# A change to a kernel

A Trainium2 kernel in raw Bass. Each change is traced through the code before it is run; then its result is given, and at the end why.

## The inputs

From the reference program:

~~~python
kernel_name = 'mk_rec_standalone_d1_rec_r8_d56f49'
~~~

The reference program's inputs, by name, type and shape:

~~~text
r_feature_vals: float32 [1024, 39]
r_feature_ids: int32 [1024, 39]
L0_rec_emb: float32 [125000, 16]
L0_rec_bias_emb: float32 [125000, 1]
L0_rec_cin_W0: float32 [200, 1521]
L0_rec_cin_b0: float32 [200]
L0_rec_cin_W1: float32 [200, 3900]
L0_rec_cin_b1: float32 [200]
L0_rec_cin_W2: float32 [200, 3900]
L0_rec_cin_b2: float32 [200]
L0_rec_dnn_W0: float32 [400, 624]
L0_rec_dnn_b0: float32 [400]
L0_rec_dnn_W1: float32 [400, 400]
L0_rec_dnn_b1: float32 [400]
L0_rec_fc_W: float32 [1, 800]
L0_rec_fc_b: float32 [1]
~~~

## The kernel

This version passes the check below.

~~~python
from contextlib import ExitStack
import concourse.bass as bass
from concourse import mybir
P = 128
BATCH = 1024
FIELDS = 39
DIM = 16
VOCAB = 125000
EMB_COLS = DIM + 1
OUTS = 200
HID = 100
DNN = 400
TILES = BATCH // P
CHUNKS = TILES * DIM
SHIFTS = FIELDS // 2 + 1
PAIRS = SHIFTS * FIELDS
X_ROW = FIELDS + SHIFTS - 1
K_LAYER = [PAIRS, HID * FIELDS, HID * FIELDS]
KT = [-(-(k + 1) // P) for k in K_LAYER]
KT_ALL = sum(KT)
COL0 = [P * sum(KT[:n]) for n in range(3)]
QUARTER = 32
H_QUARTER = HID // 4
Q_COLS = QUARTER * KT[1]
GROUP = 4
GROUPS = [-(-k // GROUP) for k in KT]
RING = 4
PIECES = [1, 4, 4]
HSPLIT = [-(-(2 * GROUP * QUARTER * j) // FIELDS) for j in range(4)] + [H_QUARTER]
WHOLE = [None, 6, 3]
assert 4 * Q_COLS == P * KT[1] == P * KT[2] and H_QUARTER * FIELDS < Q_COLS
DENSE_K = [FIELDS * DIM, DNN]
ROWS = [[P] * k for k in KT] + [[min(P, k - t) for t in range(0, k, P)] for k in DENSE_K]
SIZE = [GROUP, GROUP, GROUP, 2, GROUP]
GROUPS += [-(-len(ROWS[job]) // SIZE[job]) for job in (3, 4)]
FIRST, SECOND = 3, 4
DKT = len(ROWS[FIRST]) + len(ROWS[SECOND])
STAGE = 1000
STAGES = 8
F32 = mybir.dt.float32
F32R = mybir.dt.float32r
I32 = mybir.dt.int32
ALU = mybir.AluOpType
ACT = mybir.ActivationFunctionType
AX_X = mybir.AxisListType.X
SPLIT_GROUPS = [GROUPS[0], GROUPS[1] - 1, GROUPS[2] - 1]
STEP = sum(SPLIT_GROUPS)
LAST = CHUNKS - 1
DENSE_STEP = GROUPS[FIRST] + GROUPS[SECOND]
CIN_GROUPS = STEP * CHUNKS
assert STEP % RING == 0 and DENSE_STEP % RING == 0
def first_group(i):
    return 2 * SPLIT_GROUPS[0] + SPLIT_GROUPS[1] + STEP * (i - 1)
def dense_group(i):
    return CIN_GROUPS + GROUPS[FIRST] + DENSE_STEP * (i - 1)
SLOT = first_group(1) % RING
DENSE_SLOT = dense_group(1) % RING
def groups_of(job, c):
    return [(job, c, q) for q in range(GROUPS[job])]
def whole(job, q):
    return job in (1, 2) and q == WHOLE[job]
def splits_in(groups):
    return sum(1 for job, c, q in groups if not whole(job, q))
def step_groups(i):
    l0, l1 = groups_of(0, i + 1), groups_of(1, i)
    return l0[:1] + l1[:3] + l0[1:] + l1[3:] + groups_of(2, i - 1)
L0_DONE = 4
L1_DONE = 9
def dense_groups(i):
    return groups_of(FIRST, i) + groups_of(SECOND, i - 1)
def group_tiles(job, q):
    return range(SIZE[job] * q, min(SIZE[job] * (q + 1), len(ROWS[job])))
def group_parts(job, q):
    parts = []
    for t in group_tiles(job, q):
        at = (t % SIZE[job]) * P
        if parts and parts[-1][0] == ROWS[job][t]:
            parts[-1] = (parts[-1][0], slice(parts[-1][1].start, at + P))
        else:
            parts.append((ROWS[job][t], slice(at, at + P)))
    return parts
def weights_at(layer, t):
    before = sum(KT[n] - (GROUP if WHOLE[n] is not None else 0) for n in range(layer))
    skipped = WHOLE[layer] is not None and t >= GROUP * (WHOLE[layer] + 1)
    return (before + t - (GROUP if skipped else 0)) * 2 * OUTS
def start_groups():
    return groups_of(0, 0) + groups_of(0, 1) + groups_of(1, 0)
def is_first(c):
    return isinstance(c, int) and c == 0
def tail_groups():
    return groups_of(1, LAST) + groups_of(2, LAST - 1) + groups_of(2, LAST) + groups_of(FIRST, 0) + dense_groups(1)
def rec_kernel(nc, x_store, vals, ids, table, w0_ab, w0_ba, w1, w2, d0, d0_b, d1, d1_b, fc_w, fc_b, out):
    with ExitStack() as ctx:
        def sb(name, shape, dt):
            return ctx.enter_context(nc.sbuf_tensor(name, shape, dt))
        def sem(name):
            return ctx.enter_context(nc.semaphore(name))
        W = sb("W", [P, weights_at(2, KT[2])], F32R)
        w_whole = sb("w_whole", [P, 2, GROUP, OUTS], F32)
        x_whole = sb("x_whole", [P, 2, GROUP * P], F32)
        prods = sb("prods", [P, KT_ALL * P], F32)
        xhi = sb("xhi", [P, RING, GROUP * P], F32R)
        xlo = sb("xlo", [P, RING, GROUP * P], F32R)
        xin = sb("xin", [P, 2 * DIM * X_ROW], F32)
        xq = sb("xq", [P, 2, 4, DIM * FIELDS], F32)
        raw = sb("raw", [P, FIELDS * EMB_COLS], F32)
        val = sb("val", [P, TILES * FIELDS], F32)
        idi = sb("idi", [P, TILES * FIELDS], I32)
        idf = sb("idf", [P, TILES * FIELDS], F32)
        neg = sb("neg", [P, TILES * FIELDS], F32)
        idx = sb("idx", [P, FIELDS], I32)
        fbias = sb("fbias", [P, TILES * FIELDS], F32)
        ident = sb("ident", [P, P], F32)
        fcw = sb("fcw", [P, 2 * OUTS + DNN], F32)
        fcb = sb("fcb", [P, 1], F32)
        acc_lo = sb("acc_lo", [P, 3, OUTS], F32)
        acc_sum = sb("acc_sum", [P, 3, OUTS], F32)
        hq = [sb("h1q", [P, 4, H_QUARTER], F32), sb("h2q", [P, 4, H_QUARTER], F32)]
        spent = sb("spent", [P, 3, OUTS], F32)
        part = sb("part", [P, 3 * CHUNKS], F32)
        dense_part = sb("dense_part", [P, TILES], F32)
        sums = sb("sums", [P, 4 * TILES], F32)
        total = sb("total", [P, 3 * TILES], F32)
        score = sb("score", [P, TILES], F32)
        n0, n1 = len(ROWS[FIRST]) * DNN, len(ROWS[SECOND]) * DNN
        raw_d0 = prods[:, 0:n0].rearrange("p (k o) -> p k o", o=DNN)
        raw_d1 = prods[:, n0:n0 + n1].rearrange("p (k o) -> p k o", o=DNN)
        dense_bias = prods[:, n0 + n1:n0 + n1 + 2 * DNN]
        dense_w = W[:, 0:DKT * 2 * DNN].rearrange("p (k two o) -> p k two o", two=2, o=DNN)
        assert n0 + n1 + 2 * DNN <= COL0[2] and DKT * 2 * DNN <= weights_at(2, 0)
        dense_x = raw[:, 0:DENSE_K[0]]
        at = COL0[2]
        dense_sum = [prods[:, at:at + DNN], prods[:, at + DNN:at + 2 * DNN]]
        dense_h = prods[:, at + 2 * DNN:at + 3 * DNN]
        dense_spent = prods[:, at + 3 * DNN:at + 4 * DNN]
        def quartered_products(layer):
            return prods[:, COL0[layer]:COL0[layer] + 4 * Q_COLS].rearrange("p (q c) -> p q c", q=4)
        turn = [ctx.enter_context(nc.psum_tensor(f"turn{r}", [P, GROUP * P], F32)) for r in range(RING)]
        acc = [ctx.enter_context(nc.psum_tensor(f"acc{n}", [P, 512], F32)) for n in range(3)]
        s_small = sem("small_loaded")
        s_wwhole = sem("whole_weights_loaded")
        s_fc = sem("fc_loaded")
        s_stage = [sem(f"staged{n}") for n in range(STAGES)]
        s_wsum = sem("w0_summed")
        s_whi = sem("weights_high")
        s_wlo = sem("weights_low")
        s_pad = sem("pads_set")
        s_ident = sem("ident_set")
        s_ids = sem("ids_step")
        s_mark = sem("pool_waited")
        s_idx = sem("idx_copied")
        s_gather = sem("rows_gathered")
        s_xin = sem("inputs_scaled")
        s_xstore = sem("inputs_stored")
        s_xq = sem("inputs_quartered")
        s_prod = [sem(f"products{n}") for n in range(3)]
        s_turn = [sem(f"turned{n}") for n in range(5)]
        s_xhi = sem("x_high")
        s_xlo = sem("x_low")
        s_mm = sem("split_group_multiplied")
        s_mmw = [None, sem("whole_group1_multiplied"), sem("whole_group2_multiplied")]
        s_acclo = [sem(f"acc_low_copied{n}") for n in range(3)]
        s_acc = [sem(f"acc_summed{n}") for n in range(5)]
        s_hq = [sem("h1_quartered"), sem("h2_quartered")]
        s_dot = [sem(f"fc_dotted{n}") for n in range(3)]
        s_draw = sem("dense_raw_loaded")
        s_dwhi = sem("dense_weights_high")
        s_dwlo = sem("dense_weights_low")
        s_dx = sem("dense_x_copied")
        s_dh = sem("dense_hidden")
        s_ddot = sem("dense_dotted")
        s_fin = sem("final_step")
        s_out = sem("output_stored")
        block = ctx.enter_context(nc.Block())
        per = STAGE // OUTS
        pieces = []
        for layer, src in ((0, w0_ab), (1, w1), (2, w2)):
            for t0, t1 in ([(0, KT[0])] if layer == 0 else
                           [(0, GROUP * WHOLE[layer]), (GROUP * (WHOLE[layer] + 1), KT[layer])]):
                for t in range(t0, t1, per):
                    n = min(per, t1 - t)
                    pieces.append((src, t, weights_at(layer, t), n, "first" if layer == 0 else "whole"))
                    if layer == 0:
                        pieces.append((w0_ba, t, weights_at(layer, t), n, "second"))
        splits = [i for i, p in enumerate(pieces) if p[4] != "first"]
        def staged(i):
            return prods[:, STAGE * (i % STAGES):STAGE * (i % STAGES) + pieces[i][3] * OUTS]
        def splits_before_reuse(i):
            old = i - STAGES + (pieces[i - STAGES][4] == "first")
            return sum(1 for k in splits if k <= old)
        def split_source(i):
            return staged(i - 1 if pieces[i][4] == "second" else i).rearrange("p (k o) -> p k o", o=OUTS)
        def weight_half(i, half):
            _, _, at, n, _ = pieces[i]
            return W[:, at:at + n * 2 * OUTS].rearrange("p (k two o) -> p k two o", two=2, o=OUTS)[:, :, half, :]
        @block.sync
        def _(sp):
            sp.dma_start(idi[:], ids.rearrange("(p t) m -> p (t m)", p=P)).then_inc(s_small, 16)
            sp.dma_start(val[:], vals.rearrange("(p t) m -> p (t m)", p=P)).then_inc(s_small, 16)
            for i, (src, t, at, n, kind) in enumerate(pieces):
                if i >= STAGES:
                    sp.wait_ge(s_wlo, splits_before_reuse(i))
                sp.dma_start(staged(i).rearrange("p (k o) -> p k o", k=n),
                             src[:, t:t + n, :]).then_inc(s_stage[i % STAGES], 16)
            for n, src in ((1, w1), (2, w2)):
                sp.dma_start(w_whole[:, n - 1, :, :],
                             src[:, GROUP * WHOLE[n]:GROUP * (WHOLE[n] + 1), :]).then_inc(s_wwhole, 16)
            sp.dma_start(fcw[:], fc_w.partition_broadcast(P)).then_inc(s_fc, 16)
            sp.dma_start(fcb[:], fc_b.partition_broadcast(P)).then_inc(s_fc, 16)
            def quarter_inputs(tile, reuse):
                sp.wait_ge(s_xin, 3 * tile + 3)
                if reuse:
                    sp.wait_ge(s_prod[2], (tile - 1) * (PIECES[2] * DIM))
                sp.dma_start(x_store[bass.ds(tile * P, P), :].rearrange("p (d m) -> p d m", m=FIELDS),
                             xin[:, bass.ds((tile % 2) * (DIM * X_ROW), DIM * X_ROW)].rearrange(
                                 "p (d x) -> p d x", x=X_ROW)[:, :, 0:FIELDS]).then_inc(s_xstore, 16)
                sp.wait_ge(s_xstore, 16 * tile + 16)
                for i in range(4):
                    sp.dma_start(xq[QUARTER * i:QUARTER * (i + 1), bass.ds(tile % 2, 1), :, :].squeeze(1),
                                 x_store[bass.ds(tile * P, P), :].rearrange(
                                     "(q s) x -> s q x", q=4)).then_inc(s_xq, 16)
            quarter_inputs(0, False)
            quarter_inputs(1, False)
            with sp.Fori(2, TILES) as tile:
                quarter_inputs(tile, True)
            sp.wait_ge(s_turn[0], GROUPS[0] * CHUNKS)
            sp.wait_ge(s_turn[1], GROUPS[1] * CHUNKS)
            sp.dma_start(raw_d0, d0).then_inc(s_draw, 16)
            sp.dma_start(raw_d1, d1).then_inc(s_draw, 16)
            sp.dma_start(dense_bias[:, 0:DNN], d0_b.partition_broadcast(P)).then_inc(s_draw, 16)
            sp.dma_start(dense_bias[:, DNN:2 * DNN], d1_b.partition_broadcast(P)).then_inc(s_draw, 16)
            def load_dense(tile):
                sp.dma_start(dense_x, x_store[bass.ds(tile * P, P), :]).then_inc(s_dx, 16)
            load_dense(0)
            with sp.Fori(1, TILES) as tile:
                sp.wait_ge(s_turn[FIRST], GROUPS[FIRST] * tile)
                load_dense(tile)
            sp.wait_ge(s_fin, 6)
            sp.dma_start(out.rearrange("(p t) -> p t", p=P), score[:]).then_inc(s_out, 16)
            sp.wait_ge(s_out, 16)
        @block.gpsimd
        def _(pool):
            def waited():
                pool.sem_inc(s_mark, 1)
            def copy_idx(tile):
                nc.gpsimd.tensor_copy(idx[:], idi[:, bass.ds(tile * FIELDS, FIELDS)]).then_inc(s_idx, 1)
                pool.wait_ge(s_idx, tile + 1)
                waited()
            def gather(m):
                nc.gpsimd.indirect_dma_start(
                    out=raw[:, m * EMB_COLS:(m + 1) * EMB_COLS], out_offset=None, in_=table,
                    in_offset=bass.IndirectOffsetOnAxis(ap=idx[:, m:m + 1], axis=0)).then_inc(s_gather, 16)
            def scale(tile):
                pool.wait_ge(s_gather, tile * (16 * FIELDS) + 16 * FIELDS)
                waited()
                rows = raw[:].rearrange("p (m d) -> p d m", d=EMB_COLS)
                v = val[:, bass.ds(tile * FIELDS, FIELDS)]
                x = xin[:, bass.ds((tile % 2) * (DIM * X_ROW), DIM * X_ROW)].rearrange("p (d x) -> p d x", x=X_ROW)
                more = X_ROW - FIELDS
                nc.gpsimd.tensor_tensor(x[:, :, 0:FIELDS], rows[:, 0:DIM, :],
                                        v.unsqueeze(1).broadcast_to([P, DIM, FIELDS]), ALU.mult).then_inc(s_xin, 1)
                nc.gpsimd.tensor_tensor(x[:, :, FIELDS:X_ROW], rows[:, 0:DIM, 0:more],
                                        v[:, 0:more].unsqueeze(1).broadcast_to([P, DIM, more]),
                                        ALU.mult).then_inc(s_xin, 1)
                nc.gpsimd.tensor_tensor(fbias[:, bass.ds(tile * FIELDS, FIELDS)], rows[:, DIM, :], v,
                                        ALU.mult).then_inc(s_xin, 1)
                pool.wait_ge(s_xin, 3 * tile + 3)
                waited()
            def product0(c, tile, d, reuse):
                if reuse:
                    pool.wait_ge(s_turn[0], GROUPS[0] * c)
                    waited()
                x = xin[:, bass.ds((tile % 2) * (DIM * X_ROW) + d * X_ROW, X_ROW)]
                wrapped = bass.AP(tensor=x.tensor, offset=x.offset, ap=[list(x.ap[0]), [1, SHIFTS], [1, FIELDS]])
                nc.gpsimd.tensor_tensor(
                    prods[:, 0:PAIRS].rearrange("p (s a) -> p s a", a=FIELDS),
                    x[:, 0:FIELDS].unsqueeze(1).broadcast_to([P, SHIFTS, FIELDS]), wrapped,
                    ALU.mult).then_inc(s_prod[0], 1)
            def product(layer, c, tile, d, reuse):
                pool.wait_ge(s_hq[layer - 1], 4 * c + 4)
                waited()
                out = quartered_products(layer)
                x = xq[:].rearrange("p t q x -> p (t q) x")
                x = x[:, bass.ds((tile % 2) * 4, 4), bass.ds(d * FIELDS, FIELDS)]
                for j in range(PIECES[layer]):
                    a, b = HSPLIT[j], HSPLIT[j + 1]
                    if reuse:
                        last = min(2 * j + 3, GROUPS[layer])
                        pool.wait_ge(s_turn[layer], GROUPS[layer] * (c - 1) + last)
                        waited()
                    nc.gpsimd.tensor_tensor(
                        out[:, :, a * FIELDS:b * FIELDS].rearrange("p q (h m) -> p q h m", m=FIELDS),
                        hq[layer - 1][:, :, a:b].unsqueeze(3).broadcast_to([P, 4, b - a, FIELDS]),
                        x.unsqueeze(2).broadcast_to([P, 4, b - a, FIELDS]), ALU.mult).then_inc(s_prod[layer], 1)
            def step(k, m):
                def chunk(m):
                    return k * DIM + m, k + m // DIM, m % DIM
                product0(*chunk(m + 1), True)
                product(1, *chunk(m), True)
                product(2, *chunk(m - 1), True)
            SCALE_AT = 12
            nc.gpsimd.memset(ident[:], 0.0).then_inc(s_ident, 1)
            pool.wait_ge(s_ident, 1)
            nc.gpsimd.affine_select(out=ident[:], in_=ident[:], compare_op=ALU.not_equal, fill=1.0, base=0,
                                    pattern=[[-1, P]], channel_multiplier=1).then_inc(s_ident, 1)
            pool.wait_ge(s_ids, 4)
            copy_idx(0)
            for m in range(FIELDS):
                gather(m)
            pool.wait_ge(s_small, 32)
            scale(0)
            pool.wait_ge(s_pad, 1)
            product0(0, 0, 0, False)
            product0(1, 0, 1, True)
            pool.wait_ge(s_xq, 64)
            product(1, 0, 0, 0, False)
            product0(2, 0, 2, True)
            product(1, 1, 0, 1, True)
            product(2, 0, 0, 0, False)
            with pool.Fori(0, TILES - 1) as k:
                copy_idx(k + 1)
                for j in range(DIM):
                    for m in range(FIELDS):
                        if m * SCALE_AT // FIELDS == j:
                            gather(m)
                    if j == SCALE_AT:
                        pool.wait_ge(s_xq, 64 * k + 64)
                        scale(k + 1)
                    if j == 14:
                        pool.wait_ge(s_xq, 64 * k + 128)
                    step(k, j + 2)
            with pool.Fori(2, DIM - 1) as d:
                t = TILES - 1
                product0(d + (t * DIM + 1), t, d + 1, True)
                product(1, d + t * DIM, t, d, True)
                product(2, d + (t * DIM - 1), t, d - 1, True)
            product(1, LAST, TILES - 1, DIM - 1, True)
            product(2, LAST - 1, TILES - 1, DIM - 2, True)
            product(2, LAST, TILES - 1, DIM - 1, True)
        @block.tensor
        def _(pe):
            def turn_group(n, slot, job, c, q):
                if not (isinstance(n, int) and n < RING):
                    pe.wait_ge(s_xlo, n - (RING - 1))
                if job == 0:
                    pe.wait_ge(s_prod[0], c + 1)
                elif job == FIRST:
                    pe.wait_ge(s_dx, 16 * c + 16)
                else:
                    pe.wait_ge(s_dh, c + 1)
                src = prods if job == 0 else dense_x if job == FIRST else dense_h
                for t in group_tiles(job, q):
                    rows, at = ROWS[job][t], (t % SIZE[job]) * P
                    mm = pe.transpose(turn[slot][0:rows, at:at + P], src[:, t * P:t * P + rows], ident[:])
                mm.then_inc(s_turn[job], 1)
            def multiply_group(n, slot, job, c, q):
                if whole(job, q):
                    pe.wait_ge(s_turn[job], GROUPS[job] * c + (q + 1))
                else:
                    pe.wait_ge(s_xlo, n + 1)
                bank = acc[job] if job < 3 else acc[job - 3]
                first, last = q == 0, q == GROUPS[job] - 1
                if first and not is_first(c):
                    pe.wait_ge(s_acc[job], c)
                elif first and job >= 3:
                    pe.wait_ge(s_acc[job - 3], CHUNKS)
                    pe.wait_ge(s_dwlo, 2)
                tiles = group_tiles(job, q)
                for t in tiles:
                    start, end = first and t == tiles[0], last and t == tiles[-1]
                    rows, at = ROWS[job][t], (t % SIZE[job]) * P
                    if whole(job, q):
                        mm = pe.matmul(bank[:, 0:OUTS], x_whole[:, job - 1, at:at + P],
                                       w_whole[:, job - 1, t % GROUP, :], start=False, stop=False,
                                       skip_group_check=True)
                        continue
                    hi, lo = xhi[0:rows, slot, at:at + P], xlo[0:rows, slot, at:at + P]
                    if job < 3:
                        w = W[:, weights_at(job, t):weights_at(job, t) + 2 * OUTS]
                        pe.matmul(bank[:, 0:2 * OUTS], hi, w, start=start, stop=end, skip_group_check=True)
                        mm = pe.matmul(bank[:, 0:OUTS], lo, w[:, 0:OUTS], start=False, stop=end,
                                       skip_group_check=True)
                    else:
                        k = t if job == FIRST else len(ROWS[FIRST]) + t
                        whi, wlo = dense_w[0:rows, k, 0, :], dense_w[0:rows, k, 1, :]
                        pe.matmul(bank[:, 0:DNN], hi, whi, start=start, stop=False)
                        pe.matmul(bank[:, 0:DNN], hi, wlo, start=False, stop=False)
                        mm = pe.matmul(bank[:, 0:DNN], lo, whi, start=False, stop=end)
                mm.then_inc(s_mmw[job] if whole(job, q) else s_mm, 1)
            def run(n0, slot0, groups, ahead, fresh=False):
                following = groups + ahead
                def turn_ahead(g):
                    if g < len(following) and following[g][0] not in (1, 2):
                        before = splits_in(following[:g])
                        turn_group(n0 + before, (slot0 + before) % RING, *following[g])
                if fresh:
                    for g in range(2):
                        turn_ahead(g)
                for g in range(len(groups)):
                    turn_ahead(g + 2)
                    before = splits_in(groups[:g])
                    multiply_group(n0 + before, (slot0 + before) % RING, *groups[g])
            pe.wait_ge(s_ident, 2)
            pe.wait_ge(s_pad, 1)
            pe.wait_ge(s_wwhole, 32)
            run(0, 0, start_groups(), step_groups(1)[:2], fresh=True)
            run(first_group(1), SLOT, step_groups(1), step_groups(2)[:2])
            with pe.Fori(2, LAST - 1) as i:
                run(first_group(i), SLOT, step_groups(i), step_groups(i + 1)[:2])
            run(first_group(LAST - 1), SLOT, step_groups(LAST - 1), tail_groups()[:2])
            run(first_group(LAST), SLOT, tail_groups(), dense_groups(2)[:2])
            with pe.Fori(2, TILES - 1) as i:
                run(dense_group(i), DENSE_SLOT, dense_groups(i), dense_groups(i + 1)[:2])
            run(dense_group(TILES - 1), DENSE_SLOT, dense_groups(TILES - 1), [])
            run(dense_group(TILES), DENSE_SLOT, groups_of(SECOND, TILES - 1), [], fresh=True)
        @block.scalar
        def _(act):
            for s, i in enumerate(splits):
                if pieces[i][4] == "second":
                    act.wait_ge(s_wsum, s + 1)
                else:
                    act.wait_ge(s_stage[i % STAGES], 16 * (i // STAGES + 1))
                nc.scalar.activation(weight_half(i, 0), split_source(i), ACT.Copy).then_inc(s_whi, 1)
            def high(n, slot, job, c, q):
                act.wait_ge(s_turn[job], GROUPS[job] * c + (q + 1))
                if not (isinstance(n, int) and n < RING):
                    act.wait_ge(s_mm, n - (RING - 1))
                for rows, cols in group_parts(job, q):
                    op = nc.scalar.activation(xhi[0:rows, slot, cols], turn[slot][0:rows, cols], ACT.Copy)
                op.then_inc(s_xhi, 1)
            def low_copy(layer, c, n_last):
                act.wait_ge(s_mm, n_last + 1)
                if not is_first(c):
                    act.wait_ge(s_acc[layer], c)
                nc.scalar.activation(acc_lo[:, layer, :], acc[layer][:, OUTS:2 * OUTS],
                                     ACT.Copy).then_inc(s_acclo[layer], 1)
            def quarter(layer, c, i):
                act.wait_ge(s_acc[layer], c + 1)
                if not is_first(c):
                    act.wait_ge(s_prod[layer + 1], PIECES[layer + 1] * c)
                for q in range(4):
                    op = nc.scalar.activation(
                        hq[layer][QUARTER * i:QUARTER * (i + 1), q, :],
                        acc_sum[QUARTER * q:QUARTER * (q + 1), layer, H_QUARTER * i:H_QUARTER * (i + 1)], ACT.Relu)
                op.then_inc(s_hq[layer], 1)
            def dense_relu(tile):
                act.wait_ge(s_acc[FIRST], tile + 1)
                if not is_first(tile):
                    act.wait_ge(s_turn[SECOND], tile)
                nc.scalar.activation(dense_h, dense_sum[0], ACT.Relu).then_inc(s_dh, 1)
            def dense_split(n, src, k0):
                act.wait_ge(s_draw, 64)
                act.wait_ge(s_mm, first_group(LAST) + SPLIT_GROUPS[1])
                nc.scalar.activation(dense_w[:, k0:k0 + n, 0, :], src, ACT.Copy).then_inc(s_dwhi, 1)
            def run(n0, slot0, groups, then):
                for g in range(len(groups)):
                    if not whole(groups[g][0], groups[g][2]):
                        before = splits_in(groups[:g])
                        high(n0 + before, (slot0 + before) % RING, *groups[g])
                    for what in then.get(g, ()):
                        what()
            run(0, 0, start_groups(), {
                1: [lambda: low_copy(0, 0, 1)] + [lambda i=i: quarter(0, 0, i) for i in range(4)],
                5: [lambda: low_copy(0, 1, 3)],
                11: [lambda i=i: quarter(0, 1, i) for i in range(4)]})
            def step(i, n, second=False):
                groups = step_groups(i)
                then = {g: [] for g in range(len(groups))}
                if second:
                    then[1] += [lambda: low_copy(1, i - 1, n - 1)]
                    then[2] += [lambda k=k: quarter(1, i - 1, k) for k in range(4)]
                else:
                    then[1] += [lambda: low_copy(2, i - 2, n - 1)]
                then[L0_DONE + 2] += [lambda: low_copy(0, i + 1, n + splits_in(groups[:L0_DONE]))]
                for k in range(4):
                    then[L0_DONE + 3 + k // 2] += [lambda k=k: quarter(0, i + 1, k)]
                    then[L1_DONE + 5 + k // 2] += [lambda k=k: quarter(1, i, k)]
                then[L1_DONE + 2] += [lambda: low_copy(1, i, n + splits_in(groups[:L1_DONE]))]
                run(n, SLOT, groups, then)
            step(1, first_group(1), second=True)
            with act.Fori(2, LAST - 1) as i:
                step(i, first_group(i))
            step(LAST - 1, first_group(LAST - 1))
            n = first_group(LAST)
            tail = tail_groups()
            def last_number(g):
                return n + splits_in(tail[:g])
            run(n, SLOT, tail, {
                1: [lambda: low_copy(2, LAST - 2, n - 1)],
                9: [lambda: low_copy(1, LAST, last_number(7))],
                11: [lambda: quarter(1, LAST, 0), lambda: quarter(1, LAST, 1)],
                12: [lambda: quarter(1, LAST, 2), lambda: quarter(1, LAST, 3)],
                17: [lambda: low_copy(2, LAST - 1, last_number(15))],
                18: [lambda: dense_split(len(ROWS[FIRST]), raw_d0, 0)],
                20: [lambda: dense_split(len(ROWS[SECOND]), raw_d1, len(ROWS[FIRST]))],
                25: [lambda: low_copy(2, LAST, last_number(23))],
                28: [lambda: dense_relu(0)]})
            with act.Fori(2, TILES - 1) as i:
                run(dense_group(i), DENSE_SLOT, dense_groups(i), {0: [lambda: dense_relu(i - 1)]})
            run(dense_group(TILES - 1), DENSE_SLOT, dense_groups(TILES - 1), {0: [lambda: dense_relu(TILES - 2)]})
            dense_relu(TILES - 1)
            run(dense_group(TILES), DENSE_SLOT, groups_of(SECOND, TILES - 1), {})
        @block.vector
        def _(dve):
            dve.wait_ge(s_small, 32)
            nc.vector.tensor_copy(idf[:], idi[:]).then_inc(s_ids, 1)
            dve.wait_ge(s_ids, 1)
            nc.vector.tensor_scalar(neg[:], idf[:], 0.0, float(VOCAB), ALU.is_lt, ALU.mult).then_inc(s_ids, 1)
            dve.wait_ge(s_ids, 2)
            nc.vector.tensor_tensor(idf[:], idf[:], neg[:], ALU.add).then_inc(s_ids, 1)
            dve.wait_ge(s_ids, 3)
            nc.vector.tensor_scalar(idi[:], idf[:], 0.0, float(VOCAB - 1), ALU.max, ALU.min).then_inc(s_ids, 1)
            for s, i in enumerate(splits):
                if pieces[i][4] == "second":
                    for k in (i - 1, i):
                        dve.wait_ge(s_stage[k % STAGES], 16 * (k // STAGES + 1))
                    nc.vector.tensor_tensor(staged(i - 1), staged(i - 1), staged(i), ALU.add).then_inc(s_wsum, 1)
                dve.wait_ge(s_whi, s + 1)
                nc.vector.tensor_tensor(weight_half(i, 1), split_source(i), weight_half(i, 0).bitcast(F32),
                                        ALU.subtract).then_inc(s_wlo, 1)
            dve.wait_ge(s_wlo, len(splits))
            for layer in range(3):
                if layer == 0:
                    nc.vector.memset(prods[:, PAIRS:PAIRS + 1], 1.0)
                    nc.vector.memset(prods[:, PAIRS + 1:KT[0] * P], 0.0)
                else:
                    pad, one = quartered_products(layer), H_QUARTER * FIELDS
                    nc.vector.memset(pad[:, :, one:one + 1], 1.0)
                    last = nc.vector.memset(pad[:, :, one + 1:Q_COLS], 0.0)
            last.then_inc(s_pad, 1)
            dve.wait_ge(s_fc, 32)
            def turn_group(n, slot, layer, c, q):
                dve.wait_ge(s_prod[layer], PIECES[layer] * c + (q // 2 + 1))
                tiles = len(group_tiles(layer, q))
                if whole(layer, q):
                    if not is_first(c):
                        dve.wait_ge(s_mmw[layer], c)
                    place = x_whole[:, layer - 1, 0:tiles * P]
                else:
                    dve.wait_ge(s_xlo, n - (RING - 1))
                    place = turn[slot][:, 0:tiles * P]
                at = group_tiles(layer, q)[0] * QUARTER
                src = quartered_products(layer)[:, :, at:at + tiles * QUARTER]
                nc.vector.transpose(place.rearrange("p (t q s) -> p t q s", q=4, s=QUARTER),
                                    src.rearrange("p q (t k) -> p t q k", k=QUARTER)).then_inc(s_turn[layer], 1)
            def low(n, slot, job, c, q):
                dve.wait_ge(s_xhi, n + 1)
                for rows, cols in group_parts(job, q):
                    op = nc.vector.tensor_tensor(xlo[0:rows, slot, cols], turn[slot][0:rows, cols],
                                                 xhi[0:rows, slot, cols].bitcast(F32), ALU.subtract)
                op.then_inc(s_xlo, 1)
            def add(layer, c):
                dve.wait_ge(s_acclo[layer], c + 1)
                if not is_first(c):
                    dve.wait_ge(s_dot[layer], c)
                    if layer < 2:
                        dve.wait_ge(s_hq[layer], 4 * c)
                nc.vector.tensor_tensor(acc_sum[:, layer, :], acc[layer][:, 0:OUTS], acc_lo[:, layer, :],
                                        ALU.add).then_inc(s_acc[layer], 1)
            def dot(layer, c):
                o, f, n = ((HID, 0, HID), (HID, HID, HID), (0, 2 * HID, OUTS))[layer]
                dve.wait_ge(s_acc[layer], c + 1)
                nc.vector.scalar_tensor_tensor(
                    out=spent[:, layer, 0:n], in0=acc_sum[:, layer, o:o + n], scalar=0.0, in1=fcw[:, f:f + n],
                    op0=ALU.max, op1=ALU.mult,
                    accum_out=part[:, bass.ds(c + layer * CHUNKS, 1)]).then_inc(s_dot[layer], 1)
            def dense_add(layer, tile):
                last = dense_group(tile) + 2 if layer == 0 else dense_group(tile + 1) + 3
                if layer == 0 and is_first(tile):
                    last = CIN_GROUPS + 2
                dve.wait_ge(s_mm, last + 1)
                if not is_first(tile):
                    if layer == 0:
                        dve.wait_ge(s_dh, tile)
                    else:
                        dve.wait_ge(s_ddot, tile)
                nc.vector.tensor_tensor(dense_sum[layer], acc[layer][:, 0:DNN],
                                        dense_bias[:, layer * DNN:(layer + 1) * DNN],
                                        ALU.add).then_inc(s_acc[FIRST + layer], 1)
            def dense_dot(tile):
                dve.wait_ge(s_acc[SECOND], tile + 1)
                nc.vector.scalar_tensor_tensor(
                    out=dense_spent, in0=dense_sum[1], scalar=0.0, in1=fcw[:, 2 * OUTS:2 * OUTS + DNN],
                    op0=ALU.max, op1=ALU.mult,
                    accum_out=dense_part[:, bass.ds(tile, 1)]).then_inc(s_ddot, 1)
            def dense_split(s, n, src, k0):
                dve.wait_ge(s_dwhi, s + 1)
                nc.vector.tensor_tensor(dense_w[:, k0:k0 + n, 1, :], src, dense_w[:, k0:k0 + n, 0, :].bitcast(F32),
                                        ALU.subtract).then_inc(s_dwlo, 1)
            def run(n0, slot0, groups, then, ahead=()):
                following = groups + list(ahead)
                for g in range(len(groups)):
                    if g + 2 < len(following) and following[g + 2][0] in (1, 2):
                        before = splits_in(following[:g + 2])
                        turn_group(n0 + before, (slot0 + before) % RING, *following[g + 2])
                    if not whole(groups[g][0], groups[g][2]):
                        before = splits_in(groups[:g])
                        low(n0 + before, (slot0 + before) % RING, *groups[g])
                    for what in then.get(g, ()):
                        what()
            run(0, 0, start_groups(), {
                1: [lambda: add(0, 0), lambda: dot(0, 0)],
                5: [lambda: add(0, 1), lambda: dot(0, 1)]}, step_groups(1)[:2])
            def step(i, n, second=False, last=False):
                ahead = tail_groups()[:2] if last else step_groups(i + 1)[:2]
                run(n, SLOT, step_groups(i), {
                    1: [(lambda: add(1, i - 1)) if second else (lambda: add(2, i - 2))],
                    2: [(lambda: dot(1, i - 1)) if second else (lambda: dot(2, i - 2))],
                    L0_DONE + 2: [lambda: add(0, i + 1)],
                    L0_DONE + 3: [lambda: dot(0, i + 1)],
                    L1_DONE + 2: [lambda: add(1, i)],
                    L1_DONE + 3: [lambda: dot(1, i)]}, ahead)
            step(1, first_group(1), second=True)
            with dve.Fori(2, LAST - 1) as i:
                step(i, first_group(i))
            step(LAST - 1, first_group(LAST - 1), last=True)
            run(first_group(LAST), SLOT, tail_groups(), {
                1: [lambda: add(2, LAST - 2)],
                2: [lambda: dot(2, LAST - 2)],
                9: [lambda: add(1, LAST)],
                10: [lambda: dot(1, LAST)],
                17: [lambda: add(2, LAST - 1)],
                18: [lambda: dot(2, LAST - 1), lambda: dense_split(0, len(ROWS[FIRST]), raw_d0, 0)],
                20: [lambda: dense_split(1, len(ROWS[SECOND]), raw_d1, len(ROWS[FIRST]))],
                25: [lambda: add(2, LAST)],
                26: [lambda: dot(2, LAST)],
                28: [lambda: dense_add(0, 0)]})
            def dense_step(i):
                run(dense_group(i), DENSE_SLOT, dense_groups(i), {
                    0: [lambda: dense_add(0, i - 1)],
                    1: [lambda: dense_add(1, i - 2), lambda: dense_dot(i - 2)]})
            with dve.Fori(2, TILES - 1) as i:
                dense_step(i)
            dense_step(TILES - 1)
            dense_add(0, TILES - 1)
            dense_add(1, TILES - 2)
            dense_dot(TILES - 2)
            run(dense_group(TILES), DENSE_SLOT, groups_of(SECOND, TILES - 1), {})
            n = dense_group(TILES)
            dve.wait_ge(s_mm, n + 1)
            dve.wait_ge(s_ddot, TILES - 1)
            nc.vector.tensor_tensor(dense_sum[1], acc[1][:, 0:DNN], dense_bias[:, DNN:2 * DNN],
                                    ALU.add).then_inc(s_acc[SECOND], 1)
            dense_dot(TILES - 1)
            for layer in range(3):
                dve.wait_ge(s_dot[layer], CHUNKS)
            dve.wait_ge(s_xin, 3 * TILES)
            nc.vector.tensor_reduce(sums[:, 0:3 * TILES], part[:].rearrange("p (n d) -> p n d", d=DIM),
                                    AX_X, ALU.add).then_inc(s_fin, 1)
            nc.vector.tensor_reduce(sums[:, 3 * TILES:4 * TILES], fbias[:].rearrange("p (t m) -> p t m", m=FIELDS),
                                    AX_X, ALU.add).then_inc(s_fin, 1)
            dve.wait_ge(s_fin, 2)
            T = TILES
            nc.vector.tensor_tensor(total[:, 0:T], sums[:, 0:T], sums[:, T:2 * T], ALU.add).then_inc(s_fin, 1)
            nc.vector.tensor_tensor(total[:, T:2 * T], sums[:, 2 * T:3 * T], sums[:, 3 * T:4 * T],
                                    ALU.add).then_inc(s_fin, 1)
            dve.wait_ge(s_fin, 4)
            nc.vector.tensor_tensor(total[:, 2 * T:3 * T], total[:, 0:T], total[:, T:2 * T], ALU.add).then_inc(s_fin, 1)
            dve.wait_ge(s_fin, 5)
            dve.wait_ge(s_ddot, TILES)
            nc.vector.scalar_tensor_tensor(out=score[:], in0=total[:, 2 * T:3 * T], scalar=fcb[:, 0:1],
                                           in1=dense_part[:], op0=ALU.add, op1=ALU.add).then_inc(s_fin, 1)
def kernel(**inputs):
    import numpy as np
    import concourse.bacc as bacc
    from concourse.bass_utils import run_bass_kernel_spmd
    a = {k: np.asarray(v) for k, v in inputs.items()}
    def rows_to_tiles(rows, tiles):
        full = np.zeros((tiles * P, rows.shape[1]), np.float32)
        full[:rows.shape[0]] = rows
        return np.ascontiguousarray(full.reshape(tiles, P, -1).transpose(1, 0, 2))
    w0 = a["L0_rec_cin_W0"]
    field = np.arange(FIELDS)
    left = np.tile(field, SHIFTS)
    right = (left + np.repeat(np.arange(SHIFTS), FIELDS)) % FIELDS
    ab = np.concatenate([w0[:, left * FIELDS + right].T, a["L0_rec_cin_b0"][None]])
    ba = np.zeros((PAIRS, OUTS), np.float32)
    ba[FIELDS:] = w0[:, right[FIELDS:] * FIELDS + left[FIELDS:]].T
    def quartered_rows(n):
        used = H_QUARTER * FIELDS
        full = np.zeros((4, Q_COLS, OUTS), np.float32)
        full[:, :used] = a[f"L0_rec_cin_W{n}"].T.reshape(4, used, OUTS)
        full[0, used] = a[f"L0_rec_cin_b{n}"]
        return np.ascontiguousarray(
            full.reshape(4, KT[n], QUARTER, OUTS).transpose(0, 2, 1, 3).reshape(P, KT[n], OUTS))
    d0 = a["L0_rec_dnn_W0"].reshape(DNN, FIELDS, DIM).transpose(2, 1, 0).reshape(DIM * FIELDS, DNN)
    arrays = {
        "vals": a["r_feature_vals"],
        "ids": a["r_feature_ids"],
        "table": np.concatenate([a["L0_rec_emb"], a["L0_rec_bias_emb"]], axis=1),
        "w0_ab": rows_to_tiles(ab, KT[0]),
        "w0_ba": rows_to_tiles(ba, KT[0]),
        "w1": quartered_rows(1),
        "w2": quartered_rows(2),
        "d0": rows_to_tiles(d0, len(ROWS[FIRST])),
        "d0_b": a["L0_rec_dnn_b0"],
        "d1": rows_to_tiles(a["L0_rec_dnn_W1"].T, len(ROWS[SECOND])),
        "d1_b": a["L0_rec_dnn_b1"],
        "fc_w": a["L0_rec_fc_W"].reshape(-1),
        "fc_b": a["L0_rec_fc_b"],
    }
    nc = bacc.Bacc("TRN2", target_bir_lowering=False, num_devices=1)
    args = [nc.dram_tensor(n, v.shape, mybir.dt.from_np(v.dtype), kind="ExternalInput").ap()
            for n, v in arrays.items()]
    args.append(nc.dram_tensor("scores", (BATCH,), F32, kind="ExternalOutput").ap())
    x_store = nc.dram_tensor("x_store", (BATCH, DIM * FIELDS), F32, kind="Internal").ap()
    rec_kernel(nc, x_store, *args)
    r = run_bass_kernel_spmd(nc, [{n: np.ascontiguousarray(v) for n, v in arrays.items()}], core_ids=[0])
    return r.results[0]["scores"]
~~~

## The check

Each version is built for the chip and then run in the instruction-level simulator with its race detector on. The run must end, and the outputs must be finite and agree with the reference within bounds. A version can fail by a data race, a semaphore race, a deadlock, NaN or inf, wrong values, a read of memory that it has not written, or a refusal by the build. The simulator fills memory that was never written with NaN and refuses most reads of bytes that still belong to an earlier tile.

## Change 1, to the kernel above

~~~diff
--- before.py
+++ after.py
@@ -66,6 +66,7 @@
     return l0[:1] + l1[:3] + l0[1:] + l1[3:] + groups_of(2, i - 1)
 L0_DONE = 4
 L1_DONE = 9
+LOW_AT = 1
 def dense_groups(i):
     return groups_of(FIRST, i) + groups_of(SECOND, i - 1)
 def group_tiles(job, q):
@@ -113,8 +114,8 @@
         ident = sb("ident", [P, P], F32)
         fcw = sb("fcw", [P, 2 * OUTS + DNN], F32)
         fcb = sb("fcb", [P, 1], F32)
-        acc_lo = sb("acc_lo", [P, 3, OUTS], F32)
-        acc_sum = sb("acc_sum", [P, 3, OUTS], F32)
+        ident_r = sb("ident_r", [P, P], F32R)
+        acc_lo = sb("acc_lo", [P, 3, OUTS], F32R)
         hq = [sb("h1q", [P, 4, H_QUARTER], F32), sb("h2q", [P, 4, H_QUARTER], F32)]
         spent = sb("spent", [P, 3, OUTS], F32)
         part = sb("part", [P, 3 * CHUNKS], F32)
@@ -146,6 +147,7 @@
         s_wlo = sem("weights_low")
         s_pad = sem("pads_set")
         s_ident = sem("ident_set")
+        s_ident_r = sem("ident_r_set")
         s_ids = sem("ids_step")
         s_mark = sem("pool_waited")
         s_idx = sem("idx_copied")
@@ -160,7 +162,7 @@
         s_mm = sem("split_group_multiplied")
         s_mmw = [None, sem("whole_group1_multiplied"), sem("whole_group2_multiplied")]
         s_acclo = [sem(f"acc_low_copied{n}") for n in range(3)]
-        s_acc = [sem(f"acc_summed{n}") for n in range(5)]
+        s_acc = [sem(f"acc_whole{n}") for n in range(5)]
         s_hq = [sem("h1_quartered"), sem("h2_quartered")]
         s_dot = [sem(f"fc_dotted{n}") for n in range(3)]
         s_draw = sem("dense_raw_loaded")
@@ -361,9 +363,15 @@
                 bank = acc[job] if job < 3 else acc[job - 3]
                 first, last = q == 0, q == GROUPS[job] - 1
                 if first and not is_first(c):
-                    pe.wait_ge(s_acc[job], c)
+                    if job >= 3:
+                        pe.wait_ge(s_acc[job], c)
+                    else:
+                        pe.wait_ge(s_dot[job], c)
+                        if job < 2:
+                            pe.wait_ge(s_hq[job], 4 * c)
                 elif first and job >= 3:
-                    pe.wait_ge(s_acc[job - 3], CHUNKS)
+                    pe.wait_ge(s_dot[job - 3], CHUNKS)
+                    pe.wait_ge(s_hq[job - 3], 4 * CHUNKS)
                     pe.wait_ge(s_dwlo, 2)
                 tiles = group_tiles(job, q)
                 for t in tiles:
@@ -387,7 +395,11 @@
                         pe.matmul(bank[:, 0:DNN], hi, wlo, start=False, stop=False)
                         mm = pe.matmul(bank[:, 0:DNN], lo, whi, start=False, stop=end)
                 mm.then_inc(s_mmw[job] if whole(job, q) else s_mm, 1)
-            def run(n0, slot0, groups, ahead, fresh=False):
+            def add_low(layer, c):
+                pe.wait_ge(s_acclo[layer], c + 1)
+                pe.matmul(acc[layer][:, 0:OUTS], ident_r[:], acc_lo[:, layer, :], start=False, stop=True,
+                          skip_group_check=True).then_inc(s_acc[layer], 1)
+            def run(n0, slot0, groups, ahead, then, fresh=False):
                 following = groups + ahead
                 def turn_ahead(g):
                     if g < len(following) and following[g][0] not in (1, 2):
@@ -400,21 +412,32 @@
                     turn_ahead(g + 2)
                     before = splits_in(groups[:g])
                     multiply_group(n0 + before, (slot0 + before) % RING, *groups[g])
+                    if g in then:
+                        add_low(*then[g])
             pe.wait_ge(s_ident, 2)
             pe.wait_ge(s_pad, 1)
             pe.wait_ge(s_wwhole, 32)
-            run(0, 0, start_groups(), step_groups(1)[:2], fresh=True)
-            run(first_group(1), SLOT, step_groups(1), step_groups(2)[:2])
+            pe.wait_ge(s_ident_r, 1)
+            run(0, 0, start_groups(), step_groups(1)[:2], {1: (0, 0), 5: (0, 1), 11: (1, 0)}, fresh=True)
+            def step(i, second=False, last=False):
+                then = {L0_DONE + LOW_AT + 1: (0, i + 1), L1_DONE + LOW_AT + 1: (1, i)}
+                if not second:
+                    then[LOW_AT] = (2, i - 2)
+                run(first_group(i), SLOT, step_groups(i), (tail_groups() if last else step_groups(i + 1))[:2], then)
+            step(1, second=True)
             with pe.Fori(2, LAST - 1) as i:
-                run(first_group(i), SLOT, step_groups(i), step_groups(i + 1)[:2])
-            run(first_group(LAST - 1), SLOT, step_groups(LAST - 1), tail_groups()[:2])
-            run(first_group(LAST), SLOT, tail_groups(), dense_groups(2)[:2])
+                step(i)
+            step(LAST - 1, last=True)
+            run(first_group(LAST), SLOT, tail_groups(), dense_groups(2)[:2],
+                {LOW_AT: (2, LAST - 2), 8 + LOW_AT: (1, LAST), 16 + LOW_AT: (2, LAST - 1), 24 + LOW_AT: (2, LAST)})
             with pe.Fori(2, TILES - 1) as i:
-                run(dense_group(i), DENSE_SLOT, dense_groups(i), dense_groups(i + 1)[:2])
-            run(dense_group(TILES - 1), DENSE_SLOT, dense_groups(TILES - 1), [])
-            run(dense_group(TILES), DENSE_SLOT, groups_of(SECOND, TILES - 1), [], fresh=True)
+                run(dense_group(i), DENSE_SLOT, dense_groups(i), dense_groups(i + 1)[:2], {})
+            run(dense_group(TILES - 1), DENSE_SLOT, dense_groups(TILES - 1), [], {})
+            run(dense_group(TILES), DENSE_SLOT, groups_of(SECOND, TILES - 1), [], {}, fresh=True)
         @block.scalar
         def _(act):
+            act.wait_ge(s_ident, 2)
+            nc.scalar.activation(ident_r[:], ident[:], ACT.Copy).then_inc(s_ident_r, 1)
             for s, i in enumerate(splits):
                 if pieces[i][4] == "second":
                     act.wait_ge(s_wsum, s + 1)
@@ -441,7 +464,7 @@
                 for q in range(4):
                     op = nc.scalar.activation(
                         hq[layer][QUARTER * i:QUARTER * (i + 1), q, :],
-                        acc_sum[QUARTER * q:QUARTER * (q + 1), layer, H_QUARTER * i:H_QUARTER * (i + 1)], ACT.Relu)
+                        acc[layer][QUARTER * q:QUARTER * (q + 1), H_QUARTER * i:H_QUARTER * (i + 1)], ACT.Relu)
                 op.then_inc(s_hq[layer], 1)
             def dense_relu(tile):
                 act.wait_ge(s_acc[FIRST], tile + 1)
@@ -462,19 +485,17 @@
             run(0, 0, start_groups(), {
                 1: [lambda: low_copy(0, 0, 1)] + [lambda i=i: quarter(0, 0, i) for i in range(4)],
                 5: [lambda: low_copy(0, 1, 3)],
-                11: [lambda i=i: quarter(0, 1, i) for i in range(4)]})
+                11: [lambda i=i: quarter(0, 1, i) for i in range(4)]
+                    + [lambda: low_copy(1, 0, first_group(1) - 1)] + [lambda i=i: quarter(1, 0, i) for i in range(4)]})
             def step(i, n, second=False):
                 groups = step_groups(i)
                 then = {g: [] for g in range(len(groups))}
-                if second:
-                    then[1] += [lambda: low_copy(1, i - 1, n - 1)]
-                    then[2] += [lambda k=k: quarter(1, i - 1, k) for k in range(4)]
-                else:
+                if not second:
                     then[1] += [lambda: low_copy(2, i - 2, n - 1)]
                 then[L0_DONE + 2] += [lambda: low_copy(0, i + 1, n + splits_in(groups[:L0_DONE]))]
                 for k in range(4):
                     then[L0_DONE + 3 + k // 2] += [lambda k=k: quarter(0, i + 1, k)]
-                    then[L1_DONE + 5 + k // 2] += [lambda k=k: quarter(1, i, k)]
+                    then[L1_DONE + 4 + k // 2] += [lambda k=k: quarter(1, i, k)]
                 then[L1_DONE + 2] += [lambda: low_copy(1, i, n + splits_in(groups[:L1_DONE]))]
                 run(n, SLOT, groups, then)
             step(1, first_group(1), second=True)
@@ -549,19 +570,13 @@
                     op = nc.vector.tensor_tensor(xlo[0:rows, slot, cols], turn[slot][0:rows, cols],
                                                  xhi[0:rows, slot, cols].bitcast(F32), ALU.subtract)
                 op.then_inc(s_xlo, 1)
-            def add(layer, c):
-                dve.wait_ge(s_acclo[layer], c + 1)
-                if not is_first(c):
-                    dve.wait_ge(s_dot[layer], c)
-                    if layer < 2:
-                        dve.wait_ge(s_hq[layer], 4 * c)
-                nc.vector.tensor_tensor(acc_sum[:, layer, :], acc[layer][:, 0:OUTS], acc_lo[:, layer, :],
-                                        ALU.add).then_inc(s_acc[layer], 1)
             def dot(layer, c):
                 o, f, n = ((HID, 0, HID), (HID, HID, HID), (0, 2 * HID, OUTS))[layer]
                 dve.wait_ge(s_acc[layer], c + 1)
+                if layer < 2:
+                    dve.wait_ge(s_hq[layer], 4 * c + 4)
                 nc.vector.scalar_tensor_tensor(
-                    out=spent[:, layer, 0:n], in0=acc_sum[:, layer, o:o + n], scalar=0.0, in1=fcw[:, f:f + n],
+                    out=spent[:, layer, 0:n], in0=acc[layer][:, o:o + n], scalar=0.0, in1=fcw[:, f:f + n],
                     op0=ALU.max, op1=ALU.mult,
                     accum_out=part[:, bass.ds(c + layer * CHUNKS, 1)]).then_inc(s_dot[layer], 1)
             def dense_add(layer, tile):
@@ -599,30 +614,23 @@
                     for what in then.get(g, ()):
                         what()
             run(0, 0, start_groups(), {
-                1: [lambda: add(0, 0), lambda: dot(0, 0)],
-                5: [lambda: add(0, 1), lambda: dot(0, 1)]}, step_groups(1)[:2])
+                1: [lambda: dot(0, 0)],
+                11: [lambda: dot(0, 1)]}, step_groups(1)[:2])
             def step(i, n, second=False, last=False):
                 ahead = tail_groups()[:2] if last else step_groups(i + 1)[:2]
                 run(n, SLOT, step_groups(i), {
-                    1: [(lambda: add(1, i - 1)) if second else (lambda: add(2, i - 2))],
-                    2: [(lambda: dot(1, i - 1)) if second else (lambda: dot(2, i - 2))],
-                    L0_DONE + 2: [lambda: add(0, i + 1)],
-                    L0_DONE + 3: [lambda: dot(0, i + 1)],
-                    L1_DONE + 2: [lambda: add(1, i)],
-                    L1_DONE + 3: [lambda: dot(1, i)]}, ahead)
+                    0 if second else 3: [(lambda: dot(1, i - 1)) if second else (lambda: dot(2, i - 2))],
+                    L0_DONE + 5: [lambda: dot(0, i + 1)],
+                    L1_DONE + 6: [lambda: dot(1, i)]}, ahead)
             step(1, first_group(1), second=True)
             with dve.Fori(2, LAST - 1) as i:
                 step(i, first_group(i))
             step(LAST - 1, first_group(LAST - 1), last=True)
             run(first_group(LAST), SLOT, tail_groups(), {
-                1: [lambda: add(2, LAST - 2)],
                 2: [lambda: dot(2, LAST - 2)],
-                9: [lambda: add(1, LAST)],
-                10: [lambda: dot(1, LAST)],
-                17: [lambda: add(2, LAST - 1)],
+                13: [lambda: dot(1, LAST)],
                 18: [lambda: dot(2, LAST - 1), lambda: dense_split(0, len(ROWS[FIRST]), raw_d0, 0)],
                 20: [lambda: dense_split(1, len(ROWS[SECOND]), raw_d1, len(ROWS[FIRST]))],
-                25: [lambda: add(2, LAST)],
                 26: [lambda: dot(2, LAST)],
                 28: [lambda: dense_add(0, 0)]})
             def dense_step(i):
~~~

### Trace

1. The hunks, in order.
   - `LOW_AT = 1` is a new constant.
   - `acc_sum` goes. `ident_r` [P,P] F32R comes in, and `acc_lo` becomes F32R.
   - Semaphore `s_ident_r` is new. `s_acc` is renamed only by its string.
   - `multiply_group` changes its first-group wait from `s_acc` to `s_dot` (and `s_hq`).
   - PE gains `add_low`, an identity matmul into `acc[layer][:, 0:OUTS]` that increments `s_acc[layer]`. `run` gains `then`, used by the start, step and tail calls.
   - ACT writes `ident_r`. `quarter` reads `acc` in PSUM. The chunk-0 layer-1 work moves into the start run, and `L1_DONE + 5` becomes `+ 4`.
   - DVE loses `add`. `dot` reads `acc`, waits for `s_hq` for layers 0 and 1, and in the middle steps sits at later indices.

2. Constants. KT = [7, 31, 31], GROUPS = [2, 8, 8, 3, 1], split groups [2, 7, 7], STEP = 16, CHUNKS = 128, LAST = 127. A step has 18 groups: index 0 is (0,i+1,0), 1–3 are (1,i,0..2), 4 is (0,i+1,1), 5–9 are (1,i,3..7), 10–17 are (2,i-1,0..7). `first_group(1)` = 11.

3. Space and operands. `acc_sum` gives back 2400 bytes per partition and `ident_r` takes 512, so SBUF shrinks. The new matmul has both operands F32R in SBUF, written by ACT through `activation` as `xhi` is, and its output is fp32 PSUM in one bank. `dot` has one PSUM input, `acc`, with `fcw` in SBUF; the Trainium skill's PSUM page allows VectorE one PSUM tensor input. Does `add_low` add or overwrite? The chain's first matmul covers columns 0:400 with `start=True`, so the bits on 0:200 are set and `start=False` adds.

4. `ident_r` before use: ACT waits `s_ident` >= 2 and increments `s_ident_r`; PE waits `s_ident_r` >= 1 ahead of its first `run`. The Pool memset and `affine_select` do not depend on ACT, so this closes.

5. The removed `add` carried waits on `s_acclo`, `s_dot` and `s_hq`. `s_acclo` is now in `add_low`. Is `acc_lo` overwritten while it is read? `low_copy` waits `s_acc[layer]` >= c, which `add_low` of chunk c-1 raises on completion. Are two `dot` writes to `spent` ordered? dot(c) waits s_acc >= c+1, and PE raised that only after waiting `s_dot` >= c. ACT and DVE in one bank: `dot` waits `s_hq` >= 4c+4 for layers 0 and 1, and the next chunk's first matmul waits both.

6. Start run. PE finishes group 1, then `add_low(0,0)` needs `s_acclo[0]` >= 1. ACT at 1 runs `low_copy(0,0,1)`, which needs `s_mm` >= 2: met. ACT's four quarters then make `s_hq[0]` = 4, DVE's dot(0,0) at 1 follows, and PE group 2 passes on `s_dot[0]` >= 1. At 5, `low_copy(0,1,3)` needs `s_mm` >= 4, and `add_low(0,1)` follows.

7. Group 11 is tight. DVE first turns following[13] = (1,1,0), which needs `s_prod[1]` >= 5, so Pool's product(1,1) needs `s_hq[0]` >= 8. ACT does quarter(0,1) at 11 before `low_copy(1,0,10)`, so the 8 arrives without DVE's low 11. DVE then does low 11, PE multiplies group 11, `s_mm` = 11, and `add_low(1,0)` and quarter(1,0) complete.

8. Step 1. PE group 0 is (0,2,0) and waits `s_dot[0]` >= 2, given by dot(0,1) at DVE start 11. PE group 1 is (1,1,0) and waits `s_dot[1]` >= 1; DVE does dot(1,0) at index 0. Group 10 needs products of (2,0), so `s_hq[1]` >= 4, already supplied in step 7.

9. Middle step i. `add_low(0,i+1)` follows group 6, ACT's quarters are at 7 and 8, and dot(0,i+1) at 9, ahead of the next step's group 0. `add_low(1,i)` follows group 11; its low copy at 11 waits for number n+8, which is index 9. Quarters come at 13 and 14 and dot(1,i) at 15, ahead of the next step's group 1. `add_low(2,i-2)` follows group 1 and dot(2,i-2) is at 3; bank 2 is next opened at group 10. Each bank has several other groups between its last group and its reopening, and the correction fits there.

10. Does the tail keep that gap? `tail_groups()` puts (1,127,·) at 0–7, (2,126,·) at 8–15 and (2,127,·) at 16–23, then dense. Layer 2 of chunk 127 follows layer 2 of chunk 126 with nothing between. The PE calls are `{LOW_AT: (2, LAST - 2), 8 + LOW_AT: (1, LAST), 16 + LOW_AT: (2, LAST - 1), ...}`, so `add_low(2,126)` runs after the multiply of group 17.

11. PE at tail group 16: `first` is true, `is_first(127)` false and job 2, so the line is `pe.wait_ge(s_dot[job], c)`, that is `s_dot[2]` >= 127. That value needs dot(2,126), which is DVE's 127th layer-2 dot and begins with `dve.wait_ge(s_acc[layer], c + 1)`, `s_acc[2]` >= 127.

12. Who raises `s_acc[2]`? Only `add_low`. Steps 2 to 126 give chunks 0 to 124, which is 125 increments; tail group 1 gives chunk 125, the 126th. The 127th is `add_low(2,126)`, which stands after group 17 on the same PE stream, behind the wait at group 16. `groups[g]` is multiplied before `if g in then`, so nothing on PE can pass it.

13. Could another engine break the circle? The old code waited `s_acc[2]` there, raised by DVE's add at tail index 17; DVE could get there with PE parked at 16, since its low and ACT's high need only earlier multiplies. Now the increment belongs to PE itself. ACT's `low_copy(2,126)` at 17 can raise `s_acclo[2]`, but that does not raise `s_acc[2]`. The circle is PE group 16 → dot(2,126) → `add_low(2,126)` → PE group 16.

14. Other tail places: group 8 waits `s_dot[2]` >= 126, given by dot(2,125) at DVE 2 after `add_low` at 1. The dense waits `s_hq[0]`, `s_hq[1]` >= 512 match 128 chunks of 4 quarters.

15. Weighing. No race or illegal operand showed in the start, loop or step code. The hang in the tail is certain on every schedule, and comes before any output is stored. The forecast is a deadlock at the first multiply of layer 2, chunk 127.

Verdict before the run: it deadlocks (chance of passing: 3 in 100).

### Result

The version deadlocked.

~~~text
DeadlockException: Deadlock detected!
simulate(): machine quiescent with 42 timeline(s) still parked — deadlock:
  core 0 I-2528: parked on SemWait { wait: SyncWait { sync_type: semaphore, id: 149, ant_name: Some("fc_dotted2"), wait_mode: sem_ge_imm, wait_value: Some(127), wait_reg: None }, receive_overhead_ns: 29 }
  core 0 I-2548: parked on Dev
~~~

## Trying a fix

Steps 10 to 13 found it: `fc_dotted2` with `wait_value: Some(127)` is PE's `s_dot[2]` wait at tail group 16, ahead of `16 + LOW_AT: (2, LAST - 1)`. The message's second entry is cut. The correction must follow group 15, before that wait.

~~~diff
--- before.py
+++ after.py
@@ -430,5 +430,5 @@
             step(LAST - 1, last=True)
             run(first_group(LAST), SLOT, tail_groups(), dense_groups(2)[:2],
-                {LOW_AT: (2, LAST - 2), 8 + LOW_AT: (1, LAST), 16 + LOW_AT: (2, LAST - 1), 24 + LOW_AT: (2, LAST)})
+                {LOW_AT: (2, LAST - 2), 8 + LOW_AT: (1, LAST), 15: (2, LAST - 1), 24 + LOW_AT: (2, LAST)})
             with pe.Fori(2, TILES - 1) as i:
                 run(dense_group(i), DENSE_SLOT, dense_groups(i), dense_groups(i + 1)[:2], {})
~~~

After group 15 PE needs only ACT's `low_copy(2,126)` at 17. The `high` calls of groups 16 and 17 need turns by DVE and multiplies already finished. DVE's turns and lows through 18 likewise need nothing from group 16, so `dot(2,126)` can raise `s_dot[2]` to 127. No count or space changes. Dense groups reopen banks 0 and 1, whose dots and quarters are complete. The remaining risk is a fault past the old hang, or a value error not yet seen. Chance of passing: 90 in 100.

The patched version passed the check.

The run confirms that the fault is gone and that no second one shows in the check; the patched version was not run on a chip. The patch cures the cycle and keeps the whole change. It gives up the overlap of `add_low(2,126)` with groups 16 and 17, which reopening bank 2 rules out anyway. The code shows no other place to mend: the other `add_low` calls stand ahead of the waits that need them.

## Why change 1 failed

The rule comes from the code: an increment placed later on the same in-order stream cannot satisfy a chain that starts at an earlier wait there. In the original kernel DVE's `add` raised the count for the bank, so PE could park at group 16 while DVE went on.

A chip would very likely hang too (not run). The Trainium skill's TensorE page keeps matmuls in program order and lets only LDWEIGHTS move ahead, so the increment cannot overtake.

The trace in hindsight. The forecast of the trace was right. Step 12 decided it, by counting 125 + 1 increments of `s_acc[2]` before group 16 and placing the 127th after group 17; step 10 had found that layer 2 runs back to back in the tail. Step 13 rightly explained why the older wait did not close a circle. The trace named no second fault, and the patched version, which keeps the start, loop and dense code, settles for this check the identity matmul and the PSUM reads of steps 3 to 9.

To carry over. When a result moves from another engine onto the stream that waits for it, check at every wait on that stream that depends on the new increment, directly or through another engine, that the increment stands ahead of it. Places where one bank's groups follow back to back, as in the tail, leave the least room for it.
